# A change to a kernel

A Trainium2 kernel in Tile. Each change is traced through the code before it is run; then its result is given, and at the end why.

## The kernel

This version passes the check below.

~~~python
from contextlib import ExitStack
import concourse.bass as bass
import concourse.tile as tile
from concourse import mybir
from concourse.masks import make_identity
from concourse._compat import with_exitstack
F32 = mybir.dt.float32
AF = mybir.ActivationFunctionType
ALU = mybir.AluOpType
AX = mybir.AxisListType
P = 128
S = 32
Q = P // S
EPS = 1e-5
TINY = 1.1754944e-38
STRIDE = 26.010
PLACE = {
    "LD": -51.04, "ST0": -21.84, "A": 0.00, "R": 3.27, "P0": 4.29, "AP0": 6.24, "MX1": 7.17,
    "MX2": 11.19, "TX": 18.91, "QK0": 47.48, "QE0": 49.33, "QK1": 50.16, "QE1": 52.47,
    "QK2": 58.50, "QE2": 60.35, "QK3": 67.17, "QE3": 69.02, "V": 94.91, "SC": 98.41,
    "VE": 98.53, "M": 99.62, "SM1": 100.87, "SMS": 102.08, "EXP": 103.43, "SM2": 105.41,
    "SMN": 109.08, "MS1": 110.43, "MS2": 113.43, "TS": 121.70, "O": 134.56, "OE": 135.70,
    "C1": 136.41, "Y": 141.76, "Y1": 145.32, "P1": 146.97, "AP1": 148.29, "L": 149.66,
    "E": 155.93, "E1": 156.18, "EE": 157.55, "E2": 158.85, "BT": 160.42, "BE": 160.69,
    "GT": 161.59, "GE": 163.11, "U": 164.27, "U1": 167.89, "UE": 168.70, "U2": 169.45,
    "UP": 170.26, "U3": 172.86, "P2": 174.18, "AP2": 175.50, "NX": 179.26, "NE": 180.33,
    "C3": 180.33, "Z": 182.93, "Z1": 188.34, "P3": 190.02, "AP3": 191.34, "OUT": 195.06,
}
@with_exitstack
def kernel_body(
    ctx: ExitStack,
    tc: tile.TileContext,
    x: bass.AP,
    adj: bass.AP,
    b0: bass.AP,
    wq: bass.AP,
    bq: bass.AP,
    wk: bass.AP,
    bk: bass.AP,
    wv: bass.AP,
    bv: bass.AP,
    wo: bass.AP,
    bo: bass.AP,
    w2: bass.AP,
    a2: bass.AP,
    beta: bass.AP,
    w3: bass.AP,
    b3: bass.AP,
    out: bass.AP,
):
    nc = tc.nc
    B, N, D = x.shape
    H = 8
    HD = D // H
    C = D // P
    assert N == P and D == 512 and B % 2 == 0
    QK_SCALE = 1.0 / HD**0.5
    ALPHA = 0.2
    const = ctx.enter_context(tc.tile_pool(name="const", bufs=1))
    work = ctx.enter_context(tc.tile_pool(name="work", bufs=2))
    small = ctx.enter_context(tc.tile_pool(name="small", bufs=4))
    dram = ctx.enter_context(
        tc.tile_pool(name="dram", bufs=2, space=bass.MemoryType.DRAM)
    )
    psum = ctx.enter_context(
        tc.tile_pool(name="psum", bufs=2, space=bass.MemoryType.PSUM)
    )
    def mm_tile(name):
        return psum.tile([P, 512], F32, tag="mm", name=name, bufs=4)
    def tr_tile(name):
        return psum.tile([P, C, P], F32, tag="tr", name=name, bufs=2)
    def tiny(name, n, size=1):
        return small.tile([P, size], F32, tag=name, name=f"{name}_{n}")
    adj_sb = const.tile([P, P], F32, tag="adj", name="adj_sb")
    nc.sync.dma_start(out=adj_sb, in_=adj)
    b0_sb = const.tile([P, 1], F32, tag="b0", name="b0_sb")
    nc.scalar.dma_start(out=b0_sb, in_=b0.rearrange("(p o) -> p o", o=1))
    xg = {}
    def load(b):
        xg[b] = work.tile([P, D], F32, tag="xg", name=f"xg_{b}", bufs=4)
        nc.sync.dma_start(out=xg[b], in_=x[b])
    load(0)
    load(1)
    def weight(w, name):
        t = const.tile([P, C, D], F32, tag=name, name=name)
        nc.sync.dma_start(out=t, in_=w.rearrange("(c p) f -> p c f", p=P))
        return t
    def turned_weight(w, name):
        t = const.tile([P, C, D], F32, tag=name, name=name)
        v = w.rearrange("(q c s) f -> q s c f", q=Q, s=S)
        for q in range(Q):
            nc.sync.dma_start(out=t[q * S : (q + 1) * S], in_=v[q])
        return t
    def column(v, name):
        t = const.tile([P, C], F32, tag=name, name=name)
        nc.scalar.dma_start(out=t, in_=v.rearrange("(c p) -> p c", p=P))
        return t
    def row(v, offset, size, name, pool=const, tag=None):
        t = pool.tile([P, size], F32, tag=tag or name, name=name)
        nc.scalar.dma_start(
            out=t,
            in_=bass.AP(
                tensor=v.tensor, offset=v.offset + offset, ap=[[0, P], [1, size]]
            ),
        )
        return t
    wq_sb = turned_weight(wq, "wq_sb")
    wk_sb = turned_weight(wk, "wk_sb")
    wv_sb = turned_weight(wv, "wv_sb")
    wo_sb = weight(wo, "wo_sb")
    w2_sb = weight(w2, "w2_sb")
    w3_sb = weight(w3, "w3_sb")
    bq_sb = column(bq, "bq_sb")
    bk_sb = column(bk, "bk_sb")
    bv_sb = column(bv, "bv_sb")
    bo_bc = row(bo, 0, D, "bo_bc")
    a_bc = [row(a2, i * D, D, f"a{i}_bc", work, "junk") for i in range(2)]
    beta_c = row(beta, 0, 1, "beta_c")
    b3_bc = row(b3, 0, D, "b3_bc")
    ident = const.tile([P, P], F32, tag="ident", name="ident")
    make_identity(nc, ident)
    neg_half = const.tile([P, 1], F32, tag="neg_half", name="neg_half")
    nc.gpsimd.memset(neg_half, -0.5)
    beta_id = const.tile([P, P], F32, tag="beta_id", name="beta_id")
    def transposed(src, name):
        ps = tr_tile(f"ps_{name}")
        nc.tensor.transpose(ps[:, 0, :], src, ident)
        t = const.tile([P, P], F32, tag=name, name=name)
        nc.vector.tensor_copy(t, ps[:, 0, :])
        return t
    adjT = transposed(adj_sb, "adjT")
    mask = const.tile([P, P], F32, tag="mask", name="mask")
    naT = const.tile([P, P], F32, tag="naT", name="naT")
    wa_bc = [
        const.tile([P, D], F32, tag=f"wa{i}", name=f"wa{i}_bc") for i in range(2)
    ]
    def prepare_mask():
        nc.vector.tensor_scalar(mask, adj_sb, -1.0, 1.0, op0=ALU.mult, op1=ALU.add)
        nc.vector.tensor_scalar(mask, mask, -1e9, None, op0=ALU.mult)
    def prepare_norm():
        deg = tiny("deg", 0)
        nc.vector.tensor_reduce(deg, adj_sb, AX.X, ALU.add)
        pos = tiny("pos", 0)
        nc.vector.tensor_scalar(pos, deg, 0.0, None, op0=ALU.is_gt)
        dis = tiny("dis", 0)
        nc.vector.tensor_scalar(dis, deg, TINY, None, op0=ALU.max)
        nc.gpsimd.tensor_tensor(dis, dis, neg_half, ALU.pow)
        nc.vector.tensor_tensor(dis, dis, pos, ALU.mult)
        na = work.tile([P, P], F32, tag="e", name="na_rows")
        nc.vector.tensor_scalar(na, adj_sb, dis, None, op0=ALU.mult)
        ps = tr_tile("ps_naT")
        nc.tensor.transpose(ps[:, 0, :], na, ident)
        nc.vector.tensor_scalar(naT, ps[:, 0, :], dis, None, op0=ALU.mult)
    def prepare_row():
        ps = mm_tile("ps_bo")
        for k in range(C):
            nc.tensor.matmul(
                ps,
                lhsT=bv_sb[:, k : k + 1].to_broadcast([P, P]),
                rhs=wo_sb[:, k, :],
                start=(k == 0),
                stop=(k == C - 1),
            )
        nc.vector.tensor_tensor(bo_bc, ps, bo_bc, ALU.add)
    def prepare_logits():
        nc.vector.tensor_scalar(beta_id, ident, beta_c, None, op0=ALU.mult)
        for i in range(2):
            col = tiny(f"wa_col{i}", 0, C)
            for c in range(C):
                prod = work.tile([P, D], F32, tag="m", name=f"prod_{i}_{c}")
                nc.vector.scalar_tensor_tensor(
                    prod,
                    w2_sb[:, c, :],
                    1.0,
                    a_bc[i],
                    op0=ALU.mult,
                    op1=ALU.mult,
                    accum_out=col[:, c : c + 1],
                )
            ps = tr_tile(f"ps_wa{i}")
            for c in range(C):
                nc.tensor.transpose(
                    ps[:, c, :], col[:, c : c + 1].to_broadcast([P, P]), ident
                )
            nc.vector.tensor_copy(wa_bc[i], ps.rearrange("p c f -> p (c f)"))
    mean_var, scale_shift = {}, {}
    r0, x1, dx, xT, qT, kT, pqk = {}, {}, {}, {}, {}, {}, {}
    scores, probs, sums, dp, sT, v, oT = {}, {}, {}, {}, {}, {}, {}
    x2, s12, e, bT, gT, pu, m, x3, nx, o = ({} for _ in range(10))
    def stats(t, key):
        st = tiny("st", key, 6)
        nc.vector.bn_stats(st, t)
        mean_var[key] = tiny("mv", key, 2)
        nc.vector.bn_aggr(mean_var[key], st)
    def norm(key, shift=None):
        mv = mean_var.pop(key)
        rstd = tiny("rstd", key)
        nc.gpsimd.tensor_scalar(rstd, mv[:, 1:2], EPS, None, op0=ALU.add)
        nc.gpsimd.tensor_tensor(rstd, rstd, neg_half, ALU.pow)
        mean = mv[:, 0:1]
        if shift is not None:
            mean = tiny("mean", key)
            nc.gpsimd.tensor_scalar(
                mean, mv[:, 0:1], shift, shift, op0=ALU.add, op1=ALU.subtract
            )
        off = tiny("off", key)
        nc.gpsimd.tensor_scalar(off, mean, rstd, -1.0, op0=ALU.mult, op1=ALU.mult)
        scale_shift[key] = rstd, off
    def apply(dst, src, key):
        rstd, off = scale_shift.pop(key)
        nc.scalar.activation(dst, src, AF.Identity, bias=off, scale=rstd)
    def product(ps, lhs, w):
        for k in range(C):
            nc.tensor.matmul(
                ps, lhsT=lhs(k), rhs=w[:, k, :], start=(k == 0), stop=(k == C - 1)
            )
    def ST0(b):
        stats(xg[b], f"l0_{b}")
    def A(b):
        r0[b] = mm_tile(f"ps_a_{b}")
        nc.tensor.matmul(r0[b], lhsT=adjT, rhs=xg[b], start=True, stop=True)
    def R(b):
        ps = r0[b]
        r0[b] = tiny("r", b)
        nc.vector.tensor_reduce(r0[b], ps, AX.X, ALU.max)
        nc.vector.tensor_scalar(r0[b], r0[b], b0_sb, 0.0, op0=ALU.add, op1=ALU.max)
    def P0(b):
        norm(f"l0_{b}", r0.pop(b))
    def AP0(b):
        x1[b] = work.tile([P, D], F32, tag="x1", name=f"x1_{b}", bufs=8)
        apply(x1[b], xg.pop(b), f"l0_{b}")
    def MX1(b):
        dx[b] = dram.tile([P, D], F32, tag="dx", name=f"dx_{b}")
        nc.sync.dma_start(out=dx[b], in_=x1[b])
    def MX2(b):
        t = work.tile([P, Q, P], F32, tag="xB", name=f"xB_{b}")
        src = dx.pop(b)
        for j in range(Q):
            nc.sync.dma_start(
                out=t[j * S : (j + 1) * S],
                in_=src[:, j * P : (j + 1) * P].rearrange("(i s) f -> s i f", s=S),
            )
        dx[b] = t
    def C1(b):
        nc.gpsimd.tensor_tensor(x1[b], x1[b], bo_bc, ALU.add)
    def TX(b):
        if b % 2 == 0:
            xT[b] = work.tile([P, C, 2 * P], F32, tag="xT", name=f"xT_{b}", bufs=3)
            xT[b + 1] = xT[b]
        half = xT[b][:, :, (b % 2) * P : (b % 2 + 1) * P]
        nc.vector.transpose(
            half.rearrange("p c (q s) -> p q c s", s=S),
            dx.pop(b).rearrange("p q (c s) -> p q c s", s=S),
        )
    def QK(b, i):
        b0_ = b - b % 2
        if b % 2 == 0 and i == 0:
            for t, name in ((qT, "qT"), (kT, "kT")):
                t[b] = work.tile([P, C, 2 * P], F32, tag=name, name=f"{name}_{b}")
                t[b + 1] = t[b]
        c = 2 * (b % 2) + i // 2
        dst, w, bias = ((qT, wq_sb, bq_sb), (kT, wk_sb, bk_sb))[i % 2]
        ps = mm_tile(f"ps_qk{i}_{b}")[:, : 2 * P]
        for k in range(C):
            nc.tensor.matmul(
                ps,
                lhsT=w[:, k, c * P : (c + 1) * P],
                rhs=xT[b0_][:, k, :],
                start=(k == 0),
                stop=(k == C - 1),
            )
        pqk[b, i] = dst[b0_][:, c, :], ps, bias[:, c : c + 1]
    def QE(b, i):
        dst, ps, bias = pqk.pop((b, i))
        nc.scalar.activation(dst, ps, AF.Identity, bias=bias)
    def SC(b):
        cols = slice((b % 2) * P, (b % 2 + 1) * P)
        scores[b] = [
            psum.tile([P, H // 2, P], F32, tag="sc", name=f"ps_s_{b}_{par}")
            for par in range(2)
        ]
        for c in range(C):
            for par in range(2):
                rows = slice(par * HD, (par + 1) * HD)
                nc.tensor.matmul(
                    scores[b][par][:, c, :],
                    lhsT=qT[b][rows, c, cols],
                    rhs=kT[b][rows, c, cols],
                    start=True,
                    stop=True,
                )
        qT.pop(b), kT.pop(b)
    def V(b):
        ps = mm_tile(f"ps_v_{b}")
        t = xT.pop(b)
        cols = slice((b % 2) * P, (b % 2 + 1) * P)
        product(ps, lambda k: t[:, k, cols], wv_sb)
        v[b] = ps
    def VE(b):
        t = work.tile([P, D], F32, tag="v", name=f"v_{b}", bufs=3)
        nc.scalar.copy(t, v[b])
        v[b] = t
    def M(b):
        s = work.tile([P, H, P], F32, tag="s", name=f"s_{b}")
        for par, ps in enumerate(scores.pop(b)):
            nc.vector.scalar_tensor_tensor(
                s[:, par * C : (par + 1) * C, :],
                ps,
                QK_SCALE,
                mask[:, None, :].to_broadcast([P, C, P]),
                op0=ALU.mult,
                op1=ALU.add,
            )
        probs[b] = s
    def SM1(b):
        s = probs[b]
        mx = tiny("mx", b, H)
        nc.vector.tensor_reduce(mx, s, AX.X, ALU.max)
        sums[b] = mx
    def SMS(b):
        s, mx = probs[b], sums.pop(b)
        nc.vector.tensor_tensor(
            s, s, mx[:, :, None].to_broadcast([P, H, P]), ALU.subtract
        )
    def EXP(b):
        nc.scalar.activation(probs[b], probs[b], AF.Exp)
    def SM2(b):
        sm = tiny("sm", b, H)
        nc.vector.tensor_reduce(sm, probs[b], AX.X, ALU.add)
        nc.vector.reciprocal(sm, sm)
        sums[b] = sm
    def SMN(b):
        s, sm = probs.pop(b), sums.pop(b)
        t = work.tile([P, Q, H, S], F32, tag="sP", name=f"sP_{b}")
        nc.vector.tensor_tensor(
            t.rearrange("p q h s -> p h q s"),
            s.rearrange("p h (q s) -> p h q s", s=S),
            sm[:, :, None, None].to_broadcast([P, H, Q, S]),
            ALU.mult,
        )
        probs[b] = t
    def MS1(b):
        dp[b] = dram.tile([P, Q, H * S], F32, tag="dp", name=f"dp_{b}")
        nc.sync.dma_start(
            out=dp[b], in_=probs.pop(b).rearrange("p q h s -> p q (h s)")
        )
    def MS2(b):
        t = work.tile([P, Q, H, S], F32, tag="sB", name=f"sB_{b}")
        src = dp.pop(b)
        for j in range(Q):
            nc.sync.dma_start(
                out=t[j * S : (j + 1) * S].rearrange("p q h s -> p q (h s)"),
                in_=src[:, j, :].rearrange("(i s) f -> s i f", s=S),
            )
        dp[b] = t
    def TS(b):
        sT[b] = work.tile([P, H, P], F32, tag="sT", name=f"sT_{b}")
        nc.vector.transpose(
            sT[b].rearrange("p h (q s) -> p q h s", s=S), dp.pop(b)
        )
    def O(b):
        ps = tr_tile(f"ps_o_{b}")
        t, vb = sT.pop(b), v.pop(b)
        for c in range(C):
            for par in range(2):
                h = 2 * c + par
                nc.tensor.matmul(
                    ps[par * HD : (par + 1) * HD, c, :],
                    lhsT=vb[:, h * HD : (h + 1) * HD],
                    rhs=t[:, par * C + c, :],
                    start=True,
                    stop=True,
                )
        oT[b] = ps
    def evacuate(held, b, name):
        t = work.tile([P, C, P], F32, tag=name, name=f"{name}_{b}")
        nc.scalar.copy(t, held[b])
        held[b] = t
    def OE(b):
        evacuate(oT, b, "oT")
    def Y(b):
        ps = mm_tile(f"ps_y_{b}")
        t = oT.pop(b)
        product(ps, lambda k: t[:, k, :], wo_sb)
        x2[b] = ps
    def Y1(b):
        t = work.tile([P, D], F32, tag="x2", name=f"x2_{b}", bufs=3)
        nc.vector.tensor_tensor(t, x2[b], x1.pop(b), ALU.add)
        x2[b] = t
        stats(t, f"l1_{b}")
    def P1(b):
        norm(f"l1_{b}")
    def AP1(b):
        apply(x2[b], x2[b], f"l1_{b}")
    def L(b):
        s12[b] = tiny("s12", b, 2)
        junk = work.tile([P, D], F32, tag="junk", name=f"junk_{b}")
        for i in range(2):
            nc.vector.scalar_tensor_tensor(
                junk,
                x2[b],
                1.0,
                wa_bc[i],
                op0=ALU.mult,
                op1=ALU.mult,
                accum_out=s12[b][:, i : i + 1],
            )
    def E(b):
        ps = tr_tile(f"ps_e_{b}")
        nc.tensor.transpose(ps[:, 0, :], s12[b][:, 1:2].to_broadcast([P, P]), ident)
        e[b] = ps
    def E1(b):
        z = work.tile([P, P], F32, tag="z", name=f"z_{b}")
        nc.vector.tensor_scalar(z, e[b][:, 0, :], s12.pop(b)[:, 0:1], None, op0=ALU.add)
        t = work.tile([P, P], F32, tag="e", name=f"e_{b}")
        nc.vector.scalar_tensor_tensor(t, z, ALPHA, z, op0=ALU.mult, op1=ALU.max)
        nc.vector.tensor_tensor(t, t, adj_sb, ALU.mult)
        nmx = tiny("nmx", b)
        nc.vector.tensor_reduce(nmx, t, AX.X, ALU.max, negate=True)
        e[b] = t, nmx
    def EE(b):
        t, nmx = e[b]
        rs = tiny("rs", b)
        nc.scalar.activation(t, t, AF.Exp, bias=nmx, accum_out=rs)
        e[b] = t, rs
    def E2(b):
        t, rs = e[b]
        nc.vector.reciprocal(rs, rs)
        nc.vector.scalar_tensor_tensor(
            t, t, rs, beta_id, op0=ALU.mult, op1=ALU.add
        )
        e[b] = t
    def BT(b):
        ps = tr_tile(f"ps_bT_{b}")
        nc.tensor.transpose(ps[:, 0, :], e.pop(b), ident)
        bT[b] = ps
    def BE(b):
        t = work.tile([P, P], F32, tag="bT", name=f"bT_{b}")
        nc.scalar.copy(t, bT[b][:, 0, :])
        bT[b] = t
    def GT(b):
        ps = tr_tile(f"ps_gT_{b}")
        t = bT.pop(b)
        for c in range(C):
            nc.tensor.matmul(
                ps[:, c, :],
                lhsT=x2[b][:, c * P : (c + 1) * P],
                rhs=t,
                start=True,
                stop=True,
            )
        gT[b] = ps
    def GE(b):
        evacuate(gT, b, "gT")
    def U(b):
        pu[b] = mm_tile(f"ps_u_{b}")
        t = gT.pop(b)
        product(pu[b], lambda k: t[:, k, :], w2_sb)
    def U1(b):
        m[b] = work.tile([P, D], F32, tag="m", name=f"m_{b}")
        nc.vector.tensor_scalar(m[b], pu[b], 0.0, None, op0=ALU.min)
    def UE(b):
        nc.scalar.activation(m[b], m[b], AF.Exp)
    def U2(b):
        x3[b] = work.tile([P, D], F32, tag="x3", name=f"x3_{b}", bufs=3)
        nc.vector.scalar_tensor_tensor(
            x3[b], m.pop(b), -1.0, pu.pop(b), op0=ALU.add, op1=ALU.max
        )
    def UP(b):
        nc.gpsimd.tensor_tensor(x3[b], x3[b], x2.pop(b), ALU.add)
    def U3(b):
        stats(x3[b], f"l2_{b}")
    def P2(b):
        norm(f"l2_{b}")
    def AP2(b):
        apply(x3[b], x3[b], f"l2_{b}")
    def NX(b):
        ps = tr_tile(f"ps_nx_{b}")
        for c in range(C):
            nc.tensor.matmul(
                ps[:, c, :],
                lhsT=x3[b][:, c * P : (c + 1) * P],
                rhs=naT,
                start=True,
                stop=True,
            )
        nx[b] = ps
    def NE(b):
        evacuate(nx, b, "nx")
    def C3(b):
        nc.gpsimd.tensor_tensor(x3[b], x3[b], b3_bc, ALU.add)
    def Z(b):
        ps = mm_tile(f"ps_z_{b}")
        t = nx.pop(b)
        product(ps, lambda k: t[:, k, :], w3_sb)
        o[b] = ps
    def Z1(b):
        t = work.tile([P, D], F32, tag="o", name=f"o_{b}", bufs=3)
        nc.vector.tensor_tensor(t, o[b], x3.pop(b), ALU.add)
        o[b] = t
        stats(t, f"l3_{b}")
    def P3(b):
        norm(f"l3_{b}")
    def AP3(b):
        apply(o[b], o[b], f"l3_{b}")
    def OUT(b):
        nc.sync.dma_start(out=out[b], in_=o.pop(b))
    steps = {f.__name__: f for f in (
        ST0, A, R, P0, AP0, MX1, MX2, C1, TX, SC, V, VE, M, SM1, SMS, EXP, SM2, SMN, MS1, MS2, TS,
        O, OE, Y, Y1, P1, AP1, L, E, E1, EE, E2, BT, BE, GT, GE, U, U1, UE, U2, UP, U3,
        P2, AP2, NX, NE, C3, Z, Z1, P3, AP3, OUT,
    )}
    for i in range(4):
        steps[f"QK{i}"] = lambda b, i=i: QK(b, i)
        steps[f"QE{i}"] = lambda b, i=i: QE(b, i)
    steps["LD"] = lambda b: load(b) if b >= 2 else None
    order = sorted(
        (b * STRIDE + PLACE[name], name, b) for name in steps for b in range(B)
    )
    order = [
        (PLACE["A"] + 0.5 * STRIDE, "mask", None),
        (PLACE["V"] + 0.5, "row", None),
        (PLACE["L"] - STRIDE, "logits", None),
        (PLACE["NX"] - STRIDE, "norm", None),
        *order,
    ]
    steps["mask"] = lambda _: prepare_mask()
    steps["row"] = lambda _: prepare_row()
    steps["logits"] = lambda _: prepare_logits()
    steps["norm"] = lambda _: prepare_norm()
    with tc.manual_schedule():
        for _, name, b in sorted(order, key=lambda z: z[0]):
            steps[name](b)
_INS = [
    "x",
    "adj",
    "L0_gnn_b",
    "L1_gnn_Wq",
    "L1_gnn_bq",
    "L1_gnn_Wk",
    "L1_gnn_bk",
    "L1_gnn_Wv",
    "L1_gnn_bv",
    "L1_gnn_Wo",
    "L1_gnn_bo",
    "L2_gnn_W",
    "L2_gnn_a",
    "L2_gnn_beta",
    "L3_gnn_weight",
    "L3_gnn_bias",
]
def kernel(**inputs):
    import numpy as np
    import concourse.bacc as bacc
    from concourse.bass_utils import run_bass_kernel_spmd
    nc = bacc.Bacc("TRN2", target_bir_lowering=False, num_devices=1)
    arrays, args = {}, []
    for name in _INS:
        a = np.ascontiguousarray(inputs[name])
        arrays[f"in_{name}"] = a
        args.append(
            nc.dram_tensor(
                f"in_{name}", a.shape, mybir.dt.from_np(a.dtype), kind="ExternalInput"
            ).ap()
        )
    shape = tuple(inputs["x"].shape)
    args.append(nc.dram_tensor("out_x", shape, F32, kind="ExternalOutput").ap())
    with tile.TileContext(nc) as tc:
        kernel_body(tc, *args)
    r = run_bass_kernel_spmd(nc, [arrays], core_ids=[0])
    return r.results[0]["out_x"]
~~~

## The check

Each version is built for the chip and then run in the instruction-level simulator with its race detector on. The run must end, and the outputs must be finite and agree with the reference within bounds. A version can fail by a data race, a semaphore race, a deadlock, NaN or inf, wrong values, a read of memory that it has not written, or a refusal by the build. The simulator fills memory that was never written with NaN and refuses most reads of bytes that still belong to an earlier tile. Tile gives a tile its slot at its first write; tiles of one tag take their slots in the order in which the code first writes them, while other ready work may be reordered; a deadlock over slots is found when the kernel is built.

## Change 1, to the kernel above

~~~diff
--- before.py
+++ after.py
@@ -13,19 +13,160 @@
 Q = P // S
 EPS = 1e-5
 TINY = 1.1754944e-38
-STRIDE = 26.010
-PLACE = {
-    "LD": -51.04, "ST0": -21.84, "A": 0.00, "R": 3.27, "P0": 4.29, "AP0": 6.24, "MX1": 7.17,
-    "MX2": 11.19, "TX": 18.91, "QK0": 47.48, "QE0": 49.33, "QK1": 50.16, "QE1": 52.47,
-    "QK2": 58.50, "QE2": 60.35, "QK3": 67.17, "QE3": 69.02, "V": 94.91, "SC": 98.41,
-    "VE": 98.53, "M": 99.62, "SM1": 100.87, "SMS": 102.08, "EXP": 103.43, "SM2": 105.41,
-    "SMN": 109.08, "MS1": 110.43, "MS2": 113.43, "TS": 121.70, "O": 134.56, "OE": 135.70,
-    "C1": 136.41, "Y": 141.76, "Y1": 145.32, "P1": 146.97, "AP1": 148.29, "L": 149.66,
-    "E": 155.93, "E1": 156.18, "EE": 157.55, "E2": 158.85, "BT": 160.42, "BE": 160.69,
-    "GT": 161.59, "GE": 163.11, "U": 164.27, "U1": 167.89, "UE": 168.70, "U2": 169.45,
-    "UP": 170.26, "U3": 172.86, "P2": 174.18, "AP2": 175.50, "NX": 179.26, "NE": 180.33,
-    "C3": 180.33, "Z": 182.93, "Z1": 188.34, "P3": 190.02, "AP3": 191.34, "OUT": 195.06,
+SIGNAL = 0.12
+class Step:
+    def __init__(self, engine, cost, *after, takes=(), soon=0.0, batches=None):
+        self.engine, self.cost, self.after = engine, cost, after
+        self.takes, self.soon = dict(takes), soon
+        self.batches = batches or (lambda b: True)
+    def buffers(self, b):
+        return {p: r for p, r in self.takes.items() if b % 2 == 0 or p not in PAIRS}
+    def others(self, name, b):
+        if name.endswith("+"):
+            return [(name[:-1], b), (name[:-1], b ^ 1)]
+        if name.endswith("-1"):
+            return [(name[:-2], b - 1)]
+        if name.endswith("-2"):
+            return [(name[:-2], b - 2)]
+        if name.endswith("@"):
+            return [(name[:-1], 0)]
+        return [(name, b)]
+def list_order(steps, rank, pools, n):
+    todo = {(s, b) for s in steps for b in range(n) if steps[s].batches(b)}
+    missing, users, ready = {}, {}, {}
+    for k in todo:
+        missing[k] = set()
+        ready[k] = 0.0
+    for s, b in todo:
+        for a in steps[s].after:
+            a, late = a if isinstance(a, tuple) else (a, 0.0)
+            for k in steps[s].others(a, b):
+                if k in todo:
+                    missing[s, b].add(k)
+                    users.setdefault(k, []).append(((s, b), late))
+    can = {k for k in todo if not missing[k]}
+    free, ends, taken, order = {}, {}, {p: [] for p in pools}, []
+    while todo:
+        best = None
+        for k in can:
+            s = steps[k[0]]
+            t = max(ready[k], free.get(s.engine, 0.0))
+            for p in s.buffers(k[1]):
+                if len(taken[p]) >= pools[p]:
+                    for r in taken[p][-pools[p]]:
+                        t = max(t, ends.get(r, 1e9) + SIGNAL)
+            if t >= 1e9:
+                continue
+            key = (t, rank(*k) if s.engine == "PE" else ready[k] - s.soon, k)
+            if best is None or key < best:
+                best = key
+        t, _, k = best
+        s = steps[k[0]]
+        order.append((t, *k))
+        ends[k] = free[s.engine] = t + s.cost
+        todo.discard(k)
+        can.discard(k)
+        for p, readers in s.buffers(k[1]).items():
+            taken[p].append([r for a in readers for r in s.others(a, k[1])])
+        for u, late in users.get(k, ()):
+            same = steps[u[0]].engine == s.engine and not late
+            ready[u] = max(ready[u], ends[k] + late + (0.0 if same else SIGNAL))
+            missing[u].discard(k)
+            if not missing[u]:
+                can.add(u)
+    return order
+def even(b):
+    return b % 2 == 0
+def first(b):
+    return b == 0
+POOLS = {
+    "mm": 4, "tr": 2, "sc": 1, "xg": 6, "x1": 10, "xB": 2, "xT": 3, "qT": 2, "v": 3, "s": 2,
+    "sP": 2, "sB": 2, "sT": 2, "oT": 2, "x2": 4, "z": 2, "e": 2, "bT": 2, "gT": 2, "m": 2,
+    "x3": 4, "nx": 2, "o": 3, "dx": 2, "dp": 2,
 }
+PAIRS = ("xT", "qT")
+STEPS = {
+    "MASK": Step("DVE", 0.5, "R", batches=first),
+    "WV": Step("ACT", 1.8, "QE0", batches=first),
+    "WO": Step("ACT", 0.5, "WV", batches=first),
+    "W2": Step("ACT", 1.8, "WO", batches=first),
+    "W3": Step("ACT", 1.0, "W2", batches=first),
+    "ROW": Step("PE", 3.5, ("WO", 12.0), takes={"mm": ("ROW1",)}, batches=first),
+    "ROW1": Step("DVE", 0.7, "ROW", batches=first),
+    "LOG": Step("DVE", 5.7, ("W2", 17.0), batches=first),
+    "LOG1a": Step("PE", 0.45, "LOG", takes={"tr": ("LOG2a",)}, batches=first),
+    "LOG1b": Step("PE", 0.45, "LOG", takes={"tr": ("LOG2b",)}, batches=first),
+    "LOG2a": Step("DVE", 0.65, "LOG1a", batches=first),
+    "LOG2b": Step("DVE", 0.65, "LOG1b", batches=first),
+    "NORM": Step("DVE", 1.2, "MASK", batches=first),
+    "NORM1": Step("PE", 0.2, "NORM", takes={"tr": ("NORM2",)}, batches=first),
+    "NORM2": Step("DVE", 0.3, "NORM1", batches=first),
+    "LD": Step("SP", 0.4, "LD-1", takes={"xg": ("A", "ST0", "AP0")}),
+    "ST0": Step("DVE", 0.87, ("LD", 3.1)),
+    "A": Step("PE", 0.86, ("LD", 3.1), "A-1", takes={"mm": ("R",)}),
+    "R": Step("DVE", 0.9, "A"),
+    "P0": Step("POOL", 1.5, "ST0", "R"),
+    "AP0": Step("ACT", 0.81, "P0", takes={"x1": ("Y1",)}),
+    "MX1": Step("SP", 0.4, "AP0", takes={"dx": ("MX2",)}),
+    "MX2": Step("SP", 1.8, ("MX1", 2.1), takes={"xB": ("TX",)}),
+    "C1": Step("POOL", 1.3, ("MX2", 2.0), "ROW1@"),
+    "TX": Step("DVE", 0.7, ("MX2", 2.9), "TX-1"),
+    "SC": Step("PE", 1.09, "QE0+", "QE1+", "QE2+", "QE3+", takes={"sc": ("M",)}),
+    "V": Step("PE", 3.45, "TX+", ("WV@", 7.0), takes={"mm": ("VE",)}),
+    "VE": Step("ACT", 0.57, "V", takes={"v": ("O",)}),
+    "M": Step("DVE", 1.25, "SC", "MASK@", takes={"s": ("SMN",)}),
+    "SM1": Step("DVE", 1.21, "M"),
+    "SMS": Step("DVE", 1.23, "SM1"),
+    "EXP": Step("ACT", 1.06, "SMS"),
+    "SM2": Step("DVE", 1.42, "EXP"),
+    "SMN": Step("DVE", 1.23, "SM2", takes={"sP": ("MS1",)}),
+    "MS1": Step("SP", 0.4, "SMN", takes={"dp": ("MS2",)}),
+    "MS2": Step("SP", 1.8, ("MS1", 2.7), takes={"sB": ("TS",)}),
+    "TS": Step("DVE", 1.25, ("MS2", 3.8), takes={"sT": ("O",)}),
+    "O": Step("PE", 1.02, "TS", "VE", takes={"tr": ("OE",)}),
+    "OE": Step("ACT", 0.59, "O", takes={"oT": ("Y",)}),
+    "Y": Step("PE", 3.45, "OE", ("WO@", 9.0), takes={"mm": ("Y1",)}),
+    "Y1": Step("DVE", 1.53, "Y", "C1", takes={"x2": ("UP",)}, soon=20),
+    "P1": Step("POOL", 1.2, "Y1", soon=20),
+    "AP1": Step("ACT", 0.81, "P1", soon=20),
+    "L": Step("DVE", 1.54, "AP1", "LOG2a@", "LOG2b@", soon=20),
+    "E": Step("PE", 0.14, "L", takes={"tr": ("E1",)}),
+    "E1": Step("DVE", 1.25, "E", takes={"z": (), "e": ("BT",)}, soon=20),
+    "EE": Step("ACT", 0.58, "E1", soon=20),
+    "E2": Step("DVE", 0.48, "EE", soon=20),
+    "BT": Step("PE", 0.2, "E2", takes={"tr": ("BE",)}),
+    "BE": Step("ACT", 0.27, "BT", takes={"bT": ("GT",)}, soon=20),
+    "GT": Step("PE", 1.0, "BE", takes={"tr": ("GE",)}),
+    "GE": Step("ACT", 0.59, "GT", takes={"gT": ("U",)}, soon=20),
+    "U": Step("PE", 3.45, "GE", ("W2@", 12.0), takes={"mm": ("U2",)}),
+    "U1": Step("DVE", 0.69, "U", takes={"m": ("U2",)}, soon=20),
+    "UE": Step("ACT", 0.63, "U1", soon=20),
+    "U2": Step("DVE", 0.69, "UE", takes={"x3": ("Z1",)}, soon=20),
+    "UP": Step("POOL", 1.26, "U2", soon=20),
+    "U3": Step("DVE", 0.87, "UP", soon=20),
+    "P2": Step("POOL", 1.2, "U3", soon=20),
+    "AP2": Step("ACT", 0.81, "P2", soon=20),
+    "NX": Step("PE", 0.92, "AP2", "NORM2@", takes={"tr": ("NE",)}),
+    "NE": Step("ACT", 0.59, "NX", takes={"nx": ("Z",)}, soon=20),
+    "C3": Step("POOL", 1.5, "NX"),
+    "Z": Step("PE", 3.45, "NE", ("W3@", 17.0), takes={"mm": ("Z1",)}),
+    "Z1": Step("DVE", 1.56, "Z", "C3", takes={"o": ("OUT",)}),
+    "P3": Step("POOL", 1.2, "Z1"),
+    "AP3": Step("ACT", 0.81, "P3"),
+    "OUT": Step("SP", 0.4, "AP3"),
+}
+STEPS["TX"].takes = {"xT": ("V+", "QK0+", "QK1+", "QK2+", "QK3+")}
+STEPS["QK0"] = Step("PE", 1.73, "TX+", takes={"mm": ("QE0",), "qT": ("SC+",)})
+for i in (1, 2, 3):
+    STEPS[f"QK{i}"] = Step("PE", 1.73, "TX+", f"QK{i-1}", takes={"mm": (f"QE{i}",)})
+for i in range(4):
+    STEPS[f"QE{i}"] = Step("ACT", 0.47, f"QK{i}")
+ROW = "Y QK3 V SC QK0 NX QK1 E A Z BT O GT QK2 U".split()
+LAG = dict(Y=6, QK3=3, V=4, SC=4, QK0=2, NX=7, QK1=2, E=6, A=0, Z=7, BT=6, O=5, GT=6, QK2=2, U=6)
+def rank(name, b):
+    if name not in LAG:
+        return -1.0
+    return b + LAG[name] + ROW.index(name) / len(ROW)
 @with_exitstack
 def kernel_body(
     ctx: ExitStack,
@@ -76,21 +217,21 @@
     b0_sb = const.tile([P, 1], F32, tag="b0", name="b0_sb")
     nc.scalar.dma_start(out=b0_sb, in_=b0.rearrange("(p o) -> p o", o=1))
     xg = {}
-    def load(b):
-        xg[b] = work.tile([P, D], F32, tag="xg", name=f"xg_{b}", bufs=4)
+    def LD(b):
+        xg[b] = work.tile([P, D], F32, tag="xg", name=f"xg_{b}", bufs=POOLS["xg"])
         nc.sync.dma_start(out=xg[b], in_=x[b])
-    load(0)
-    load(1)
     def weight(w, name):
         t = const.tile([P, C, D], F32, tag=name, name=name)
-        nc.sync.dma_start(out=t, in_=w.rearrange("(c p) f -> p c f", p=P))
-        return t
+        return t, lambda: nc.scalar.dma_start(
+            out=t, in_=w.rearrange("(c p) f -> p c f", p=P)
+        )
     def turned_weight(w, name):
         t = const.tile([P, C, D], F32, tag=name, name=name)
         v = w.rearrange("(q c s) f -> q s c f", q=Q, s=S)
-        for q in range(Q):
-            nc.sync.dma_start(out=t[q * S : (q + 1) * S], in_=v[q])
-        return t
+        def fetch():
+            for q in range(Q):
+                nc.scalar.dma_start(out=t[q * S : (q + 1) * S], in_=v[q])
+        return t, fetch
     def column(v, name):
         t = const.tile([P, C], F32, tag=name, name=name)
         nc.scalar.dma_start(out=t, in_=v.rearrange("(c p) -> p c", p=P))
@@ -104,19 +245,28 @@
             ),
         )
         return t
-    wq_sb = turned_weight(wq, "wq_sb")
-    wk_sb = turned_weight(wk, "wk_sb")
-    wv_sb = turned_weight(wv, "wv_sb")
-    wo_sb = weight(wo, "wo_sb")
-    w2_sb = weight(w2, "w2_sb")
-    w3_sb = weight(w3, "w3_sb")
+    wq_sb, fetch_q = turned_weight(wq, "wq_sb")
+    wk_sb, fetch_k = turned_weight(wk, "wk_sb")
+    wv_sb, fetch_v = turned_weight(wv, "wv_sb")
+    wo_sb, fetch_o = weight(wo, "wo_sb")
+    w2_sb, fetch_2 = weight(w2, "w2_sb")
+    w3_sb, fetch_3 = weight(w3, "w3_sb")
+    fetch_q()
+    fetch_k()
     bq_sb = column(bq, "bq_sb")
     bk_sb = column(bk, "bk_sb")
-    bv_sb = column(bv, "bv_sb")
-    bo_bc = row(bo, 0, D, "bo_bc")
-    a_bc = [row(a2, i * D, D, f"a{i}_bc", work, "junk") for i in range(2)]
-    beta_c = row(beta, 0, 1, "beta_c")
-    b3_bc = row(b3, 0, D, "b3_bc")
+    rows = {}
+    def WO():
+        fetch_o()
+        rows["bv"] = column(bv, "bv_sb")
+        rows["bo"] = row(bo, 0, D, "bo_bc")
+    def W2():
+        fetch_2()
+        rows["a"] = [row(a2, i * D, D, f"a{i}_bc", work, "junk") for i in range(2)]
+        rows["beta"] = row(beta, 0, 1, "beta_c")
+    def W3():
+        fetch_3()
+        rows["b3"] = row(b3, 0, D, "b3_bc")
     ident = const.tile([P, P], F32, tag="ident", name="ident")
     make_identity(nc, ident)
     neg_half = const.tile([P, 1], F32, tag="neg_half", name="neg_half")
@@ -134,10 +284,11 @@
     wa_bc = [
         const.tile([P, D], F32, tag=f"wa{i}", name=f"wa{i}_bc") for i in range(2)
     ]
-    def prepare_mask():
+    prep = {}
+    def MASK():
         nc.vector.tensor_scalar(mask, adj_sb, -1.0, 1.0, op0=ALU.mult, op1=ALU.add)
         nc.vector.tensor_scalar(mask, mask, -1e9, None, op0=ALU.mult)
-    def prepare_norm():
+    def NORM():
         deg = tiny("deg", 0)
         nc.vector.tensor_reduce(deg, adj_sb, AX.X, ALU.add)
         pos = tiny("pos", 0)
@@ -148,41 +299,52 @@
         nc.vector.tensor_tensor(dis, dis, pos, ALU.mult)
         na = work.tile([P, P], F32, tag="e", name="na_rows")
         nc.vector.tensor_scalar(na, adj_sb, dis, None, op0=ALU.mult)
-        ps = tr_tile("ps_naT")
-        nc.tensor.transpose(ps[:, 0, :], na, ident)
-        nc.vector.tensor_scalar(naT, ps[:, 0, :], dis, None, op0=ALU.mult)
-    def prepare_row():
+        prep["na"] = na, dis
+    def NORM1():
+        prep["ps_na"] = tr_tile("ps_naT")
+        nc.tensor.transpose(prep["ps_na"][:, 0, :], prep["na"][0], ident)
+    def NORM2():
+        nc.vector.tensor_scalar(
+            naT, prep["ps_na"][:, 0, :], prep["na"][1], None, op0=ALU.mult
+        )
+    def ROW():
         ps = mm_tile("ps_bo")
         for k in range(C):
             nc.tensor.matmul(
                 ps,
-                lhsT=bv_sb[:, k : k + 1].to_broadcast([P, P]),
+                lhsT=rows["bv"][:, k : k + 1].to_broadcast([P, P]),
                 rhs=wo_sb[:, k, :],
                 start=(k == 0),
                 stop=(k == C - 1),
             )
-        nc.vector.tensor_tensor(bo_bc, ps, bo_bc, ALU.add)
-    def prepare_logits():
-        nc.vector.tensor_scalar(beta_id, ident, beta_c, None, op0=ALU.mult)
+        prep["bo"] = ps
+    def ROW1():
+        nc.vector.tensor_tensor(rows["bo"], prep["bo"], rows["bo"], ALU.add)
+    def LOG():
+        nc.vector.tensor_scalar(beta_id, ident, rows["beta"], None, op0=ALU.mult)
         for i in range(2):
-            col = tiny(f"wa_col{i}", 0, C)
+            col = prep[i] = tiny(f"wa_col{i}", 0, C)
             for c in range(C):
                 prod = work.tile([P, D], F32, tag="m", name=f"prod_{i}_{c}")
                 nc.vector.scalar_tensor_tensor(
                     prod,
                     w2_sb[:, c, :],
                     1.0,
-                    a_bc[i],
+                    rows["a"][i],
                     op0=ALU.mult,
                     op1=ALU.mult,
                     accum_out=col[:, c : c + 1],
                 )
-            ps = tr_tile(f"ps_wa{i}")
-            for c in range(C):
-                nc.tensor.transpose(
-                    ps[:, c, :], col[:, c : c + 1].to_broadcast([P, P]), ident
-                )
-            nc.vector.tensor_copy(wa_bc[i], ps.rearrange("p c f -> p (c f)"))
+    def LOG1(i):
+        ps = prep["wa", i] = tr_tile(f"ps_wa{i}")
+        for c in range(C):
+            nc.tensor.transpose(
+                ps[:, c, :], prep[i][:, c : c + 1].to_broadcast([P, P]), ident
+            )
+    def LOG2(i):
+        nc.vector.tensor_copy(
+            wa_bc[i], prep["wa", i].rearrange("p c f -> p (c f)")
+        )
     mean_var, scale_shift = {}, {}
     r0, x1, dx, xT, qT, kT, pqk = {}, {}, {}, {}, {}, {}, {}
     scores, probs, sums, dp, sT, v, oT = {}, {}, {}, {}, {}, {}, {}
@@ -227,7 +389,7 @@
     def P0(b):
         norm(f"l0_{b}", r0.pop(b))
     def AP0(b):
-        x1[b] = work.tile([P, D], F32, tag="x1", name=f"x1_{b}", bufs=8)
+        x1[b] = work.tile([P, D], F32, tag="x1", name=f"x1_{b}", bufs=POOLS["x1"])
         apply(x1[b], xg.pop(b), f"l0_{b}")
     def MX1(b):
         dx[b] = dram.tile([P, D], F32, tag="dx", name=f"dx_{b}")
@@ -242,7 +404,7 @@
             )
         dx[b] = t
     def C1(b):
-        nc.gpsimd.tensor_tensor(x1[b], x1[b], bo_bc, ALU.add)
+        nc.gpsimd.tensor_tensor(x1[b], x1[b], rows["bo"], ALU.add)
     def TX(b):
         if b % 2 == 0:
             xT[b] = work.tile([P, C, 2 * P], F32, tag="xT", name=f"xT_{b}", bufs=3)
@@ -384,7 +546,7 @@
         product(ps, lambda k: t[:, k, :], wo_sb)
         x2[b] = ps
     def Y1(b):
-        t = work.tile([P, D], F32, tag="x2", name=f"x2_{b}", bufs=3)
+        t = work.tile([P, D], F32, tag="x2", name=f"x2_{b}", bufs=POOLS["x2"])
         nc.vector.tensor_tensor(t, x2[b], x1.pop(b), ALU.add)
         x2[b] = t
         stats(t, f"l1_{b}")
@@ -462,7 +624,7 @@
     def UE(b):
         nc.scalar.activation(m[b], m[b], AF.Exp)
     def U2(b):
-        x3[b] = work.tile([P, D], F32, tag="x3", name=f"x3_{b}", bufs=3)
+        x3[b] = work.tile([P, D], F32, tag="x3", name=f"x3_{b}", bufs=POOLS["x3"])
         nc.vector.scalar_tensor_tensor(
             x3[b], m.pop(b), -1.0, pu.pop(b), op0=ALU.add, op1=ALU.max
         )
@@ -488,7 +650,7 @@
     def NE(b):
         evacuate(nx, b, "nx")
     def C3(b):
-        nc.gpsimd.tensor_tensor(x3[b], x3[b], b3_bc, ALU.add)
+        nc.gpsimd.tensor_tensor(x3[b], x3[b], rows["b3"], ALU.add)
     def Z(b):
         ps = mm_tile(f"ps_z_{b}")
         t = nx.pop(b)
@@ -505,32 +667,23 @@
         apply(o[b], o[b], f"l3_{b}")
     def OUT(b):
         nc.sync.dma_start(out=out[b], in_=o.pop(b))
-    steps = {f.__name__: f for f in (
-        ST0, A, R, P0, AP0, MX1, MX2, C1, TX, SC, V, VE, M, SM1, SMS, EXP, SM2, SMN, MS1, MS2, TS,
-        O, OE, Y, Y1, P1, AP1, L, E, E1, EE, E2, BT, BE, GT, GE, U, U1, UE, U2, UP, U3,
-        P2, AP2, NX, NE, C3, Z, Z1, P3, AP3, OUT,
+    do = {f.__name__: f for f in (
+        LD, ST0, A, R, P0, AP0, MX1, MX2, C1, TX, SC, V, VE, M, SM1, SMS, EXP, SM2, SMN, MS1,
+        MS2, TS, O, OE, Y, Y1, P1, AP1, L, E, E1, EE, E2, BT, BE, GT, GE, U, U1, UE, U2, UP,
+        U3, P2, AP2, NX, NE, C3, Z, Z1, P3, AP3, OUT,
     )}
     for i in range(4):
-        steps[f"QK{i}"] = lambda b, i=i: QK(b, i)
-        steps[f"QE{i}"] = lambda b, i=i: QE(b, i)
-    steps["LD"] = lambda b: load(b) if b >= 2 else None
-    order = sorted(
-        (b * STRIDE + PLACE[name], name, b) for name in steps for b in range(B)
-    )
-    order = [
-        (PLACE["A"] + 0.5 * STRIDE, "mask", None),
-        (PLACE["V"] + 0.5, "row", None),
-        (PLACE["L"] - STRIDE, "logits", None),
-        (PLACE["NX"] - STRIDE, "norm", None),
-        *order,
-    ]
-    steps["mask"] = lambda _: prepare_mask()
-    steps["row"] = lambda _: prepare_row()
-    steps["logits"] = lambda _: prepare_logits()
-    steps["norm"] = lambda _: prepare_norm()
+        do[f"QK{i}"] = lambda b, i=i: QK(b, i)
+        do[f"QE{i}"] = lambda b, i=i: QE(b, i)
+    do["WV"] = lambda b: fetch_v()
+    for f in (MASK, NORM, NORM1, NORM2, WO, W2, W3, ROW, ROW1, LOG):
+        do[f.__name__] = lambda b, f=f: f()
+    for i in range(2):
+        do[f"LOG1{'ab'[i]}"] = lambda b, i=i: LOG1(i)
+        do[f"LOG2{'ab'[i]}"] = lambda b, i=i: LOG2(i)
     with tc.manual_schedule():
-        for _, name, b in sorted(order, key=lambda z: z[0]):
-            steps[name](b)
+        for _, name, b in list_order(STEPS, rank, POOLS, B):
+            do[name](b)
 _INS = [
     "x",
     "adj",
~~~

### Trace

1. The diff, in order.
- `STRIDE`/`PLACE` give way to `Step`, `list_order`, `POOLS`, `STEPS` and `rank`, which set the order of all steps.
- `LD` replaces `load`; tag `xg` goes from 4 to 6 buffers of [128,512] F32.
- Weights return a tile and a fetch closure; fetches move from `nc.sync` to `nc.scalar`.
- `bv`, `bo`, `a`, `beta` and `b3` are filled in `WO`, `W2`, `W3` through `rows`.
- `MASK`, `NORM*`, `ROW*`, `LOG*` split the preparations; tags `e`, `tr`, `mm`, `m`.
- `x1` goes from 8 to 10, `x2` from 3 to 4, `x3` from 3 to 4.
- `C1` and `C3` read `rows[...]`; the final loop runs `list_order(STEPS, rank, POOLS, B)`.

2. New names: who writes them first?
`WO` sets `rows["bv"]` and `rows["bo"]`; `ROW` follows `("WO", 12.0)`, `ROW1` follows `ROW`, and `C1` follows `"ROW1@"`. `W2` sets `rows["a"]` and `rows["beta"]` before `LOG`. `W3` follows `W2` on ACT early, long before `C3`, which follows `NX`. `fetch_q()` and `fetch_k()` run before the loop, and `V` names `("WV@", 7.0)`. The 7.0 is only a model figure, but the data wait comes from the tracked DMA write. Every name has its writer.

3. Operands. `ROW1` on DVE takes one PSUM input and one SBUF input, which is legal. `NORM2` reads one PSUM tile with an SBUF scalar. `LOG1` writes four 128-column transposes into one bank. POOL still touches SBUF only. PSUM banks: `mm` 4 + `tr` 2 + `sc` 2 = 8, unchanged.

4. In-place adds. `C1` writes `x1[b]` after `MX1` read it to DRAM; `C1` follows `MX2`, so it is traced after `MX1`, and the tracked WAR edge holds it. `C3` follows `NX`, and `Z1` follows `C3`. `UP` pops `x2[b]` only after `GT`, through `GE`, `U`, `U1`, `UE`, `U2`. These close.

5. Does SBUF still hold the pools? Growth is 2+2+1+1 = 6 tiles of 2048 = 12288 bytes per partition, so the total is needed. Large `const` tiles: six weights 6×8192 = 49152; `bo_bc`, `b3_bc` 4096; `wa0`, `wa1` 4096; `adj`, `ident`, `beta_id`, `adjT`, `mask`, `naT` 6×512 = 3072. Sum 60416.

6. `work`, in bytes: `xg` 12288, `x1` 20480, `xB` 4096, `xT` 12288, `qT` 8192, `kT` 8192, `v` 6144, `s` 8192, `sP` 8192, `sB` 8192, `sT` 8192, `oT` 4096, `x2` 8192, `junk` 4096, `z` 1024, `e` 1024, `bT` 1024, `gT` 4096, `m` 4096, `x3` 8192, `nx` 4096, `o` 6144. Sum 150528. With `const`: 210944.

7. Small tiles. A slot is padded to 32 bytes per partition. `const` has `b0`, `bq`, `bk`, `bv`, `beta_c`, `neg_half`: 6×32 = 192. `small` has 16 tags (`deg`, `pos`, `dis`, `wa_col0`, `wa_col1`, `st`, `mv`, `rstd`, `mean`, `off`, `r`, `mx`, `sm`, `s12`, `nmx`, `rs`) × 4 × 32 = 2048. Total 210944 + 192 + 2048 = 213184.

8. The limit. The Trainium skill's SBUF page gives 224 KiB active less a 16 KiB descriptor scratch, about 208 KiB: 229376 − 16384 = 212992. The total exceeds it by 192 bytes. Before the change it was 200896, which fits. Unpadded, the total would be 210944 + 60 + 688 = 211692 and would fit, so the finding rests on the 32-byte padding and on the page's rounded figure.

9. Can the generated order block on a tag that `POOLS` leaves out? `mv` has 4 buffers and is not listed. `ST0(b)` on DVE writes `mv`; `P0(b)` reads it after `R(b)`, which is also on DVE and needs `A(b)`. First trips: DVE takes `ST0(0)` 3.5, `ST0(1)` 4.37, `ST0(2)` 5.24, `R(0)` 6.11, `ST0(3)` 7.01, `ST0(4)` 7.88, `R(1)` 8.75, `ST0(5)` 9.65. `ST0(5)` needs the slot of `P0(1)`, whose `R(1)` stands earlier on DVE, so that closes.

10. A middle trip. `QK0(0)` becomes ready near 25 us. The ranks of `QK` for b = 0..3 stay below 6 and that of `A(10)` is 10.5, so where both can start at the same time they go first, and 16 products at 1.73 would hold PE for about 28 us. Meanwhile `LD(b)` needs only `AP0(b-6)`, so if `A(10)` waited, `LD` would reach about 15, and `ST0(10)` to `ST0(15)` would become ready. `ST0(14)` would then need a fifth live `mv` slot, while `R(10)`, which would lead to a release, would stand behind it on DVE. With B of 16 or more this looks like a cycle; B is not printed.

11. Other order hazards. `V(b)` pops `xT[b]` with no `after` on `QK`, and `QK0(b+1)` is not gated by `qT`. Both lean on `rank`: `QK3(b+1)` at b+4.07 precedes `V(b)` at b+4.13, and `SC(b-3)` at b+1.2 precedes `QK0(b)`. No inversion was found in the startup walked here.

12. Weighing. The space overrun depends on neither B nor the modelled times, and it is met when the pools are laid out. The `mv` cycle depends on B and on the greedy order. The forecast is a refusal by the build for lack of SBUF space, with a slot deadlock as the second candidate.

Verdict before the run: the build refuses it (chance of passing: 21 in 100).

### Result

The version was refused by the build.

~~~text
ValueError: Not enough space for pool "small" with 2 kb per partition, max_allocated=0 in MemoryType.SB. There was 1.65625 kb per partition left
  Pool allocated at kernel.py:202
  line 722, in kernel: kernel_body(tc, *args)
~~~

## Trying a fix

Steps 5 to 8 found the overrun: pool "small" wants 2 kb, 16 tags of four 32-byte slots, but 1.65625 kb, 1696 bytes, is left, so 352 are short. Single slots for five once-written tags save 480. Steps 10 and 11 name order hazards, closed here too.

~~~diff
--- before.py
+++ after.py
@@ -83,5 +83,5 @@
     "mm": 4, "tr": 2, "sc": 1, "xg": 6, "x1": 10, "xB": 2, "xT": 3, "qT": 2, "v": 3, "s": 2,
     "sP": 2, "sB": 2, "sT": 2, "oT": 2, "x2": 4, "z": 2, "e": 2, "bT": 2, "gT": 2, "m": 2,
-    "x3": 4, "nx": 2, "o": 3, "dx": 2, "dp": 2,
+    "x3": 4, "nx": 2, "o": 3, "dx": 2, "dp": 2, "mv": 4, "rstd": 4, "r": 4,
 }
 PAIRS = ("xT", "qT")
@@ -103,9 +103,9 @@
     "NORM2": Step("DVE", 0.3, "NORM1", batches=first),
     "LD": Step("SP", 0.4, "LD-1", takes={"xg": ("A", "ST0", "AP0")}),
-    "ST0": Step("DVE", 0.87, ("LD", 3.1)),
-    "A": Step("PE", 0.86, ("LD", 3.1), "A-1", takes={"mm": ("R",)}),
-    "R": Step("DVE", 0.9, "A"),
-    "P0": Step("POOL", 1.5, "ST0", "R"),
-    "AP0": Step("ACT", 0.81, "P0", takes={"x1": ("Y1",)}),
+    "ST0": Step("DVE", 0.87, ("LD", 3.1), "R", takes={"mv": ("P0",)}),
+    "A": Step("PE", 0.86, ("LD", 3.1), "A-1", takes={"mm": ("R",), "x1": ("Y1",)}),
+    "R": Step("DVE", 0.9, "A", takes={"r": ("P0",)}),
+    "P0": Step("POOL", 1.5, "ST0", "R", takes={"rstd": ("AP0",)}),
+    "AP0": Step("ACT", 0.81, "P0"),
     "MX1": Step("SP", 0.4, "AP0", takes={"dx": ("MX2",)}),
     "MX2": Step("SP", 1.8, ("MX1", 2.1), takes={"xB": ("TX",)}),
@@ -113,5 +113,5 @@
     "TX": Step("DVE", 0.7, ("MX2", 2.9), "TX-1"),
     "SC": Step("PE", 1.09, "QE0+", "QE1+", "QE2+", "QE3+", takes={"sc": ("M",)}),
-    "V": Step("PE", 3.45, "TX+", ("WV@", 7.0), takes={"mm": ("VE",)}),
+    "V": Step("PE", 3.45, "TX+", ("WV@", 7.0), "QK3+", takes={"mm": ("VE",)}),
     "VE": Step("ACT", 0.57, "V", takes={"v": ("O",)}),
     "M": Step("DVE", 1.25, "SC", "MASK@", takes={"s": ("SMN",)}),
@@ -127,6 +127,6 @@
     "OE": Step("ACT", 0.59, "O", takes={"oT": ("Y",)}),
     "Y": Step("PE", 3.45, "OE", ("WO@", 9.0), takes={"mm": ("Y1",)}),
-    "Y1": Step("DVE", 1.53, "Y", "C1", takes={"x2": ("UP",)}, soon=20),
-    "P1": Step("POOL", 1.2, "Y1", soon=20),
+    "Y1": Step("DVE", 1.53, "Y", "C1", takes={"x2": ("UP",), "mv": ("P1",)}, soon=20),
+    "P1": Step("POOL", 1.2, "Y1", takes={"rstd": ("AP1",)}, soon=20),
     "AP1": Step("ACT", 0.81, "P1", soon=20),
     "L": Step("DVE", 1.54, "AP1", "LOG2a@", "LOG2b@", soon=20),
@@ -144,6 +144,6 @@
     "U2": Step("DVE", 0.69, "UE", takes={"x3": ("Z1",)}, soon=20),
     "UP": Step("POOL", 1.26, "U2", soon=20),
-    "U3": Step("DVE", 0.87, "UP", soon=20),
-    "P2": Step("POOL", 1.2, "U3", soon=20),
+    "U3": Step("DVE", 0.87, "UP", takes={"mv": ("P2",)}, soon=20),
+    "P2": Step("POOL", 1.2, "U3", takes={"rstd": ("AP2",)}, soon=20),
     "AP2": Step("ACT", 0.81, "P2", soon=20),
     "NX": Step("PE", 0.92, "AP2", "NORM2@", takes={"tr": ("NE",)}),
@@ -151,11 +151,11 @@
     "C3": Step("POOL", 1.5, "NX"),
     "Z": Step("PE", 3.45, "NE", ("W3@", 17.0), takes={"mm": ("Z1",)}),
-    "Z1": Step("DVE", 1.56, "Z", "C3", takes={"o": ("OUT",)}),
-    "P3": Step("POOL", 1.2, "Z1"),
+    "Z1": Step("DVE", 1.56, "Z", "C3", takes={"o": ("OUT",), "mv": ("P3",)}),
+    "P3": Step("POOL", 1.2, "Z1", takes={"rstd": ("AP3",)}),
     "AP3": Step("ACT", 0.81, "P3"),
     "OUT": Step("SP", 0.4, "AP3"),
 }
 STEPS["TX"].takes = {"xT": ("V+", "QK0+", "QK1+", "QK2+", "QK3+")}
-STEPS["QK0"] = Step("PE", 1.73, "TX+", takes={"mm": ("QE0",), "qT": ("SC+",)})
+STEPS["QK0"] = Step("PE", 1.73, "TX+", "QK0-1", takes={"mm": ("QE0",), "qT": ("SC+",)})
 for i in (1, 2, 3):
     STEPS[f"QK{i}"] = Step("PE", 1.73, "TX+", f"QK{i-1}", takes={"mm": (f"QE{i}",)})
@@ -211,6 +211,6 @@
     def tr_tile(name):
         return psum.tile([P, C, P], F32, tag="tr", name=name, bufs=2)
-    def tiny(name, n, size=1):
-        return small.tile([P, size], F32, tag=name, name=f"{name}_{n}")
+    def tiny(name, n, size=1, bufs=4):
+        return small.tile([P, size], F32, tag=name, name=f"{name}_{n}", bufs=bufs)
     adj_sb = const.tile([P, P], F32, tag="adj", name="adj_sb")
     nc.sync.dma_start(out=adj_sb, in_=adj)
@@ -290,9 +290,9 @@
         nc.vector.tensor_scalar(mask, mask, -1e9, None, op0=ALU.mult)
     def NORM():
-        deg = tiny("deg", 0)
+        deg = tiny("deg", 0, bufs=1)
         nc.vector.tensor_reduce(deg, adj_sb, AX.X, ALU.add)
-        pos = tiny("pos", 0)
+        pos = tiny("pos", 0, bufs=1)
         nc.vector.tensor_scalar(pos, deg, 0.0, None, op0=ALU.is_gt)
-        dis = tiny("dis", 0)
+        dis = tiny("dis", 0, bufs=1)
         nc.vector.tensor_scalar(dis, deg, TINY, None, op0=ALU.max)
         nc.gpsimd.tensor_tensor(dis, dis, neg_half, ALU.pow)
@@ -324,5 +324,5 @@
         nc.vector.tensor_scalar(beta_id, ident, rows["beta"], None, op0=ALU.mult)
         for i in range(2):
-            col = prep[i] = tiny(f"wa_col{i}", 0, C)
+            col = prep[i] = tiny(f"wa_col{i}", 0, C, bufs=1)
             for c in range(C):
                 prod = work.tile([P, D], F32, tag="m", name=f"prod_{i}_{c}")
~~~

"small" falls to 11×128 + 5×32 = 1568 bytes, 128 below the space left. `mv`, `rstd` and `r` are now counted, and `A` reserves `x1`, so each release is traced before the slot's next write. The new edges keep `V` behind `QK3` and `QK0` in batch order. The risk is that the shifted greedy order leaves `list_order` without a candidate, or meets a slot tag still uncounted; neither seems likely. Chance of passing: 77 in 100.

The patched version passed the check.

The run confirms that the single slots let "small" fit; the patched version was not run on a chip. They cure the overrun at no cost in buffer depth, because each of the five tags names only one tile. "Once-written" is loose: `dis` and the `wa_col` tiles are each written by several instructions. The order hunks go further than the message asks: `ST0` gives up its overlap with `A`, and `A` waits for an `x1` slot. No run tested them alone, so their need is unproven. Fewer `xg` or `x1` buffers in `POOLS` would also free space.

## Why change 1 failed

A pool must fit whole in what the earlier pools leave of SBUF; that is the build's rule, and the padding of each slot to 32 bytes per partition is the library's. Before the change the lower `bufs` of `xg`, `x1`, `x2` and `x3` left 12288 bytes more, which hid the cost of four slots for tags that name only one tile.

On a chip. The build refuses this version, so no program exists and nothing reaches a chip.

The trace in hindsight. Steps 5 to 8 decided it; the tile sums recount correctly.

Step 8, "exceeds it by 192 bytes", holds against the page's rounded figure; the message shows a shortfall of 352. The other 160 bytes belong to no printed tile.

Step 9, "`ST0(0)` 3.5": 0.4 + 3.1 + `SIGNAL` 0.12 = 3.62. The listed starts are all 0.12 too early; their order holds.

Step 10, "The ranks of `QK` for b = 0..3 stay below 6": `QK3(3)` is 3 + 3 + 1/15 = 6.07, still below `A(10)`.

The first run settles the space doubt. The `mv` cycle, which rested on an unprinted B, stays untested: that build stopped at the pools, and the patched version counts `mv` in `POOLS` and puts `ST0` after `R`.

To carry over. When a change raises buffer counts in a nearly full SBUF, add every pool in bytes per partition, with each small slot padded to 32 bytes, and treat an estimated margin of a few hundred bytes as unsettled until the build reports the space: here the room was 160 bytes less than the estimate, while the patched pool fits with 128 bytes to spare.
